# A change to a kernel

A Trainium2 kernel in raw Bass for eight cores. Each change is traced through the code before it is run; then its result is given, and at the end why.

## The inputs

From the reference program:

~~~python
kernel_name = 'mk_flamingo_gated_d2_seqx_r4_2a418d'
~~~

The reference program's inputs, by name, type and shape, before any split over the cores:

~~~text
x: float32 [8, 100, 256]
ctx_768: float32 [8, 361, 192]
mask_BxS2_bk0: bool [8, 361]
g_xattn: float32 [2]
g_ffn: float32 [2]
L0_xattn_Wq: float32 [256, 512]
L0_xattn_Wk: float32 [192, 512]
L0_xattn_Wv: float32 [192, 512]
L0_xattn_Wo: float32 [512, 256]
L0_xattn_bo: float32 [256]
L0_ffn_wf: float32 [256, 256]
L0_ffn_uf: float32 [256, 256]
L0_ffn_bf: float32 [256]
L0_ffn_wi: float32 [256, 256]
L0_ffn_ui: float32 [256, 256]
L0_ffn_bi: float32 [256]
L0_ffn_wc: float32 [256, 256]
L0_ffn_uc: float32 [256, 256]
L0_ffn_bc: float32 [256]
L0_ffn_wo: float32 [256, 256]
L0_ffn_uo: float32 [256, 256]
L0_ffn_bo: float32 [256]
L0_ffn_in_c: float32 [256]
L1_xattn_ln_x_g: float32 [192]
L1_xattn_ln_x_b: float32 [192]
L1_xattn_ln_l_g: float32 [256]
L1_xattn_ln_l_b: float32 [256]
L1_xattn_qn_g: float32 [64]
L1_xattn_kn_g: float32 [64]
L1_xattn_Wq: float32 [256, 256]
L1_xattn_Wkv: float32 [512, 192]
L1_xattn_Wlkv: float32 [512, 256]
L1_xattn_Wo: float32 [256, 256]
L1_xattn_bo: float32 [256]
L1_ffn_router_w: float32 [32, 256]
L1_ffn_router_bias: float32 [32]
L1_ffn_gate_w: float32 [32, 128, 256]
L1_ffn_up_w: float32 [32, 128, 256]
L1_ffn_down_w: float32 [32, 256, 128]
L1_ffn_sgate_w: float32 [512, 256]
L1_ffn_sup_w: float32 [512, 256]
L1_ffn_sdown_w: float32 [256, 512]
~~~

## The kernel

This version passes the check below. Parts that the changes do not touch are left out, as marked.

~~~python
import concourse.bass as bass
from concourse import mybir
from contextlib import ExitStack
NCORES = 8
NB = 8
S = 100
D = 256
KD = D // 128
C = 192
CR = C - 128
L = 361
LE = L + 1
LT = 3
LP = LT * 128
LR = L - 2 * 128
H0 = 8
H1 = 4
DH = 64
I0 = H0 * DH
I1 = H1 * DH
NK1 = LP + S
NE = 32
NSH = 4
GROUP = 4
NGROUPS = (NSH + NE) // GROUP
PART = GROUP * D
EARLY_GROUPS = 2
BIG = 1e30
HEADS0 = NB * H0
# ... lines 30 to 32 left out
class Jobs:
# ... lines 34 to 48 left out
    def bank(self, key):
        return self.banks[self.at[key]]
    def done(self, key):
        return self.at[key] + 1
# ... lines 53 to 58 left out
def build(nc, x, consts_in, ctx, ctx_t, mask, rows, w0, wo0, wffn, wlat, wctx, wo1, wrt, wmoe, ident_in, out):
    F = mybir.dt.float32
# ... lines 61 to 64 left out
    AX = mybir.AxisListType
    with ExitStack() as stack, ExitStack() as early, ExitStack() as late:
        def sb(name, shape, dt=F, where=stack):
            return where.enter_context(nc.sbuf_tensor(name, shape, dt))
# ... lines 69 to 74 left out
        gains = sb("gains", [128, 4])
        half_bias = sb("half_bias", [128, 4])
        qk_gain = sb("qk_gain", [128, 1])
# ... lines 78 to 81 left out
        onesb = sb("onesb", [1, S], BF16)
        mask8 = sb("mask8", [1, L], mybir.dt.uint8)
        maskb = sb("maskb", [1, NK1], BF16)
        bob = sb("bob", [S, 2, D])
        X = sb("X", [S, NB, D])
        Xo = sb("Xo", [S, D])
# ... lines 88 to 94 left out
        nmax = sb("nmax", [S, HEADS0 + H1])
        esum = sb("esum", [S, HEADS0 + H1])
# ... lines 97 to 109 left out
        Wlat = sb("Wlat", [128, KD, 3 * I1])
        Wctx = sb("Wctx", [128, 2, 2 * I1])
        Wo1 = sb("Wo1", [128, KD, D])
        Wrt = sb("Wrt", [128, KD, NE])
        kT1 = sb("kT1", [128, KD, NK1])
        V1 = sb("V1", [128, LT + 1, I1])
# ... lines 116 to 121 left out
        def chunks(ap, k):
            return ap.rearrange("p (k n) -> p k n", k=k)
        w_raw = [sb(f"w_raw{i}", [128, 3 * PART]) for i in range(EARLY_GROUPS)]
# ... lines 125 to 131 left out
        cval = in_slot1(LT * C, 2 * LP, 2)
        kraw = in_slot1(LT * C + 2 * LP, LT * I1, LT)
        ksq = in_slot1(LT * C + 2 * LP + LT * I1, LT * I1, LT)
# ... lines 135 to 149 left out
        zN = sb("zN", [S, D], F, late)
        zT = sb("zT", [128, KD, S], F, late)
        sqs = osb[:, 1, :]
        ssq = sb("ssq", [S, 2 * H1], F, late)
        rq = sb("rq", [S, 2 * H1], F, late)
        qkn = osb[:, 0, :]
        qT1 = sb("qT1", [128, KD, S], F, late)
        P1last = sb("P1last", [S, 512], F, late)
# ... lines 158 to 164 stand in the diff
        prob = sb("prob", [S, NE + 8], F, late)
        rest = sb("rest", [S, NE + 8], F, late)
        top = sb("top", [S, 8], F, late)
        w_tok = sb("w_tok", [S, NE], F, late)
        lmax = sb("lmax", [S, 1], F, late)
        lsum = sb("lsum", [S, 1], F, late)
        lrec = sb("lrec", [S, 1], F, late)
        sil = sb("sil", [128, 2, GROUP * S], F, late)
# ... lines 173 to 180 stand in the diff
                 "plink",
                 "tanh_g", "whi", "zeroed", "biased", "k_split", "q_split", "wv_split", "wo_split", "ct_high", "ct_split",
                 "st0", "rs0", "xn0", "st1", "rs1", "xn1",
                 "j1", "e1a", "e1v", "h1",
# ... lines 185 to 201 stand in the diff
        ld_wq = [sem("ld_wq0"), sem("ld_wq1")]
        ld_we = [sem(f"ld_we{g}") for g in range(NGROUPS)]
        def around0(p, place):
            b, c = divmod(p, H0 // 2)
            n = b + 1
            first = [[("v", b, 2)], [("xt", n), ("wo", b - 1)], [("v", n, 0), ("x1", b - 1)], [("k", n, 1)]]
            if b % 2 == 0:
                second = [[("k", b, 2), ("q", b, 1)], [("k", b, 3), ("gc", b - 2)], [("k", n, 0), ("gf", b - 1)]]
            else:
                second = [[("k", b, 2), ("gc", b - 2)], [("k", b, 3), ("k", n, 0)], [("q", n, 0), ("gf", b - 1)]]
            second.append([("v", n, 1), ("gi", b - 1), ("ot", b)])
            keys = [key for key in (second if place else first)[c] if 0 <= key[1] < NB and (key[0] not in ("xt", "q") or key[1] % 2 == 0)]
            if place == 1 and c < LT and b == 3:
                keys.append(("ct", c))
            if place == 1 and b == NB - 1:
                keys += [[("kv", 0)], [("kv", 1), ("kv", 2)], [], []][c]
# ... lines 218 to 224 stand in the diff
            if key[0] in ("wo", "ct"):
                return "dve"
            return "act" if key[0] in ("ot", "x1", "gf", "gi", "gc", "kv", "kt") else "both"
        J1 = Jobs([bank[i] for i in (4, 5, 0, 1, 6)], [bank[1], bank[6], bank[0]], [bank[i] for i in (4, 5, 3)],
                  [(key, left_by(key)) for key in BEFORE0 + FIRST0 + [k for p in range(HEADS0 // 2) for i in range(2) for k in around0(p, i)] + AFTER0])
        SBANK = [bank[2], bank[3]]
# ... lines 231 to 237 stand in the diff
        @block.sync
        def _(sp):
            def load_ct(b):
                s = b % 2
                if b >= 2:
                    sp.wait_ge(ct_split, b - 1)
                sp.dma_start(cT[:, s, :, :], chunks(ctx_t[b], KD)).then_inc(ld_ct[s], 16)
# ... lines 245 to 251 stand in the diff
            load_half(raw_k, 0, 0, ld_wk)
            load_half(raw_q, 2, 0, ld_wq)
            for i in range(2):
                sp.dma_start(raw_v[:, i * HALF:(i + 1) * HALF], w0[1, i]).then_inc(ld_wv, 16)
            load_half(raw_k, 0, 1, ld_wk)
            load_half(raw_q, 2, 1, ld_wq)
            load_ct(1)
            sp.dma_start(consts[:, :], consts_in).then_inc(ld_small, 16)
            sp.dma_start(bob[:, 0, :], rows[0:D].partition_broadcast(S)).then_inc(ld_small, 16)
            sp.dma_start(bob[:, 1, :], rows[2 * D:3 * D].partition_broadcast(S)).then_inc(ld_small, 16)
            sp.dma_start(bo_row[:, :], rows[D:2 * D].partition_broadcast(1)).then_inc(ld_small, 16)
            sp.dma_start(X[:, 2:NB, :], chunks(x[:, 2 * D:NB * D], NB - 2)).then_inc(ld_xrest, 16)
            load_ct(2)
            sp.dma_start(WF[:, :, :, :], wffn.rearrange("p (g k n) -> p g k n", g=8, k=KD)).then_inc(ld_wf, 16)
            sp.wait_ge(k_split, 2)
            sp.dma_start(raw_k, wo0).then_inc(ld_wo, 16)
            sp.dma_start(ctok, chunks(ctx, LT)).then_inc(ld_ctok, 16)
            sp.dma_start(Wctx[:, :, :], chunks(wctx, KD)).then_inc(ld_l1, 16)
            sp.dma_start(Wlat[:, :, :], chunks(wlat, KD)).then_inc(ld_l1, 16)
            sp.dma_start(Wo1[:, :, :], chunks(wo1, KD)).then_inc(ld_l1, 16)
            sp.dma_start(Wrt[:, :, :], chunks(wrt, KD)).then_inc(ld_l1, 16)
            sp.dma_start(mask8[:, :], mask).then_inc(ld_mask, 16)
            sp.wait_ge(q_split, 2)
            sp.wait_ge(wv_split, 1)
            sp.wait_ge(wo_split, 1)
# ... lines 277 to 288 stand in the diff
        @block.gpsimd
        def _(pool):
            chain = [0]
            def own_result(ins):
                chain[0] += 1
                ins.then_inc(plink, 1)
                pool.wait_ge(plink, chain[0])
            def power(dst, src, width):
                return pool.tensor_tensor(dst, src, nhalf[0:dst.shape[0], 0:width], ALU.pow)
            pool.memset(nhalf[:, :], -0.5).then_inc(init, 1)
            pool.memset(unit[:, :], 1.0).then_inc(init, 1)
            pool.memset(onesb[:, :], 1.0).then_inc(init, 1)
            pool.memset(twos[:, :], 2.0).then_inc(init, 1)
            def split_ct1():
# ... lines 303 to 305 left out
                pool.tensor_tensor(cTs[1][:, 1, :, :], cT[:, 1, :, :], cTs[0][:, 1, :, :].bitcast(F), ALU.subtract).then_inc(ct_split, 1)
            pool.wait_ge(init, 4)
            def power0(b):
                pool.wait_ge(st0, b + 1)
                power(RS[:, 0, b:b + 1], MV[:, 0, b, 1:2], 1).then_inc(rs0, 1)
            def power1(b):
                pool.wait_ge(st1, b + 1)
                power(RS[:, 1, b:b + 1], MV[:, 1, b, 1:2], 1).then_inc(rs1, 1)
            def choose(dst, src, b, done):
                width = src.shape[0]
                if b == 0:
                    pool.tensor_scalar(dst, src, ownb[0:width, 0:1], None, ALU.mult).then_inc(done, 1)
                else:
# ... lines 319 to 321 left out
                    part = scratch[0:width, 0:n]
                    if len(src.shape) == 3:
                        part = chunks(part, KD)
                    own_result(pool.tensor_scalar(part, src, ownb[0:width, b:b + 1], None, ALU.mult))
                    pool.wait_ge(done, b)
                    pool.tensor_tensor(dst, dst, part, ALU.add).then_inc(done, 1)
                    pool.wait_ge(done, b + 1)
            def choose_x(b):
                pool.wait_ge(e1v, J1.emptied(("wo", b))[1])
                choose(Xo[:, :], X[:, b, :], b, own_x)
            def choose_t(b):
                pool.wait_ge(e1a, J1.emptied(("x1", b))[1])
# ... lines 334 to 339 left out
            pool.tensor_tensor(W0H[CR:128, 1, 1, :], src[CR:128, 1, :], W0H[CR:128, 1, 1, :].bitcast(F), ALU.subtract).then_inc(wv_split, 1)
            pool.wait_ge(whi, 6)
            pool.wait_ge(q_split, 1)
            pool.tensor_tensor(Wq0L[:, :, 256:512], half_of(raw_q, 1), W0H[:, 2, :, 256:512].bitcast(F), ALU.subtract).then_inc(q_split, 1)
# ... lines 344 to 348 left out
            pool.tensor_tensor(halves[1], wide, halves[0].bitcast(F), ALU.subtract).then_inc(wo_split, 1)
            pool.wait_ge(ld_small, 16 * 4)
            for b in range(NB):
# ... lines 352 to 356 left out
                if b == 1:
                    pool.wait_ge(cst, 1)
                    power(rstdc[:, :], mvc[:, :, 1], LT).then_inc(crs, 1)
# ... lines 360 to 364 left out
                if b == 2:
                    pool.wait_ge(ld_mask, 16)
                    pool.memset(maskb[:, L:LP], -BIG).then_inc(mask_set, 1)
                    pool.memset(maskb[:, LP:NK1], 0.0).then_inc(mask_set, 1)
                    pool.tensor_scalar(maskb[:, 0:L], mask8[:, :], BIG, -BIG, ALU.mult, ALU.add).then_inc(mask_set, 1)
                if b == NB - 1:
                    pool.wait_ge(kss, 1)
                    own_result(power(rk[:, :], ssk[:, :], LT * H1))
                    view = kraw.rearrange("p t (h d) -> p t h d", d=DH)
                    for i in range(LT):
                        pool.tensor_tensor(view[:, i, :, :], view[:, i, :, :],
                                           rk[:, i * H1:(i + 1) * H1].unsqueeze(2).broadcast_to([128, H1, DH]), ALU.mult).then_inc(knd, 1)
            power1(NB - 1)
            choose_x(NB - 1)
# ... lines 379 to 386 stand in the diff
        def _(pe):
            E1 = {"act": e1a, "dve": e1v}
            def empty(key):
                before = J1.before(key)
                if before:
                    pe.wait_ge(E1[before[0]], before[1])
            def emptied(key):
                eng, n = J1.emptied(key)
# ... lines 395 to 424 left out
            def score0(p):
# ... lines 426 to 431 left out
                lo = b % 2 * S
# ... lines 433 to 440 left out
            def turn_rows(dst, src, n):
                for k in range(n):
                    m = pe.transpose(dst[:, k * S:(k + 1) * S], src[:, k * 128:(k + 1) * 128], ident[0:S, 0:S])
                return m
# ... lines 445 to 457 left out
            def gates(dst, b, g):
                if b == NB - 1:
                    return gates_of_x(dst, b, g)
                for i in range(KD):
                    part = dst[:, i * S:(i + 1) * S]
# ... lines 463 to 467 left out
            def beside(key):
# ... lines 469 to 528 left out
                elif name == "gc":
                    m = gates(dst, b, WC_)
                elif name == "ct":
                    pe.wait_ge(cnd, 1)
                    for k, r in ((0, 128), (1, CR)):
                        m = pe.transpose(dst[0:r, k * 128:(k + 1) * 128], ctok[:, b, k * 128:k * 128 + r], ident[:, :])
                elif name == "kv":
                    if b == 0:
# ... lines 537 to 543 stand in the diff
                        m = pe.transpose(dst[:, k * 128:(k + 1) * 128], kraw[:, b, k * 128:(k + 1) * 128], ident[:, :])
                m.then_inc(j1, 1)
            def keep_busy(n):
                for i in range(n):
                    pe.matmul(bank[3][0:S, :], P[:, 0, 0:S], P[:, 1, :], start=True, stop=True)
# ... lines 549 to 569 left out
            def keep_warm(n, free):
                for i in range(n):
                    pe.matmul(free[0:S, :], ident[:, 0:S], WF[:, 0, :, :], start=True, stop=True)
            for key in AFTER0:
                if key == ("x1", NB - 1):
                    pt_wait(HEADS0 - 2)
                    pt_wait(HEADS0 - 1)
                    pe.wait_ge(expd, HEADS0)
                    pe.wait_ge(celld, NB)
                    for last in AFTER0[-3:]:
                        gates_of_cell(last)
                beside(key)
            pe.wait_ge(expd, HEADS0)
            hx = bank[2][0:S, 0:D]
            pe.matmul(hx, twos[:, :], bo_row[:, :], start=True, stop=False)
# ... lines 585 to 625 stand in the diff
                    pe.wait_ge(v_a, 1)
# ... lines 627 to 645 stand in the diff
            pe.wait_ge(yt_v, 1)
            pe.wait_ge(yt_a, 1)
            for k in range(KD):
                m = pe.matmul(bank[2][0:S, 0:NE], yT[:, k, :], Wrt[:, k, :], start=k == 0, stop=k == KD - 1)
            m.then_inc(logd, 1)
            def gate_up(g):
                pe.wait_ge(ld_we[g], 16)
                for p, (dst, ready, left) in enumerate(((GATE[g % 2], gate_d, sild), (UP[g % 2], up_d, hidd))):
                    w = part(g, p)
                    if g >= 2:
                        pe.wait_ge(left, g - 1)
                    for e in range(GROUP):
                        for k in range(KD):
                            at = (k * GROUP + e) * 128
                            m = pe.matmul(dst[:, e * S:(e + 1) * S], w[:, at:at + 128], yT[:, k, :], start=k == 0, stop=k == KD - 1)
                    m.then_inc(ready, 1)
# ... lines 662 to 674 stand in the diff
            gate_up(0)
            gate_up(1)
            for g in range(NGROUPS):
                down(g)
                if g + 2 < NGROUPS:
                    gate_up(g + 2)
        @block.scalar
        def _(act):
            def job(key):
                act.wait_ge(j1, J1.done(key))
            def copy(dst, src, scale=1.0):
                return act.activation(dst, src, ACT.Copy, scale=scale)
# ... lines 687 to 691 left out
            def high_ct(b):
                s = b % 2
                act.wait_ge(ld_ct[s], 16 * (b // 2 + 1))
                act.wait_ge(j1, J1.done(("k", b - 2, H0 // 2 - 1)))
                copy(cTs[0][:, s, :, :], cT[:, s, :, :]).then_inc(ct_high, 1)
            def exps(g):
# ... lines 698 to 700 left out
                act.activation(P[:, g % 3, 0:L], SBANK[g % AHEAD][0:S, 0:L], ACT.Exp, bias=nmax[:, g:g + 1],
                               accum_out=esum[:, g:g + 1]).then_inc(expd, 1)
            def turned(g):
# ... lines 704 to 706 left out
                copy(PTs[:, g % 2, 0:LT * S], bank[4 + g % 2][:, 0:LT * S]).then_inc(pt_a, 1)
            def out_high(b):
                act.wait_ge(normed, b + 1)
                copy(oTh[:, b % 2, :, :], chunks(oT0[:, :], 4)).then_inc(oth, 1)
            def beside(key):
# ... lines 712 to 717 left out
                if name == "xt":
                    copy(xnT0[0][:, :, :], chunks(src[:, 0:4 * S], KD)).then_inc(h1, 1)
                elif name == "x1":
                    if b >= 2:
                        act.wait_ge(own_t, b - 1)
                    copy(xT2[:, s, :, :], chunks(src[:, 0:KD * S], KD), 2.0).then_inc(e1a, 1)
                elif name == "k":
                    if key[2] == 0 and b >= 2:
                        act.wait_ge(scored, H0 * (b - 1))
                    copy(kT0[0][:, s, key[2], :], src[:, 0:LE]).then_inc(h1, 1)
                elif name == "v":
                    if key[2] == 0 and b >= 2:
                        act.wait_ge(pvd, H0 * (b - 1))
                    copy(v0[:, s, key[2], :], src[:, :]).then_inc(e1a, 1)
                elif name == "q":
                    i = key[2] * 2
                    copy(qT0[0][:, b // 2 % 2, i:i + 2, :], chunks(src[:, 0:4 * S], 2), DH ** -0.5).then_inc(h1, 1)
                elif name == "ot":
                    copy(inverse_t[:, :], src[:, 0:4 * S]).then_inc(e1a, 1)
                elif name == "gf":
# ... lines 738 to 741 left out
                    m.then_inc(e1a, 1)
                elif name == "gi":
                    for i in range(KD):
                        m = act.activation(gate_fi[:, KD + i, :], src[:, i * S:(i + 1) * S], ACT.Tanh, bias=half_bias[:, KD + i:KD + i + 1], scale=0.25)
                    m.then_inc(e1a, 1)
                elif name == "gc":
                    for i in range(KD):
                        m = act.activation(gate_c[:, i, :], src[:, i * S:(i + 1) * S], ACT.Tanh, bias=colv[:, BC + i:BC + i + 1], scale=0.5)
# ... lines 750 to 757 stand in the diff
            act.wait_ge(ld_ct[0], 16)
            high(cTs[0][:, 0, :, :], cT[:, 0, :, :])
            high_half(0, raw_k, 0, ld_wk)
            high_half(2, raw_q, 0, ld_wq)
            for key in BEFORE0[1:]:
                if key == ("q", 0, 0):
                    act.wait_ge(ld_wv, 32)
                    high(W0H[:, 1, :, :], chunks(raw_v, KD))
# ... lines 766 to 774 left out
            act.activation(gains[:, :], rowb[:, 0:4], ACT.Tanh).then_inc(tanh_g, 1)
# ... lines 776 to 787 left out
                if c == 2 and b + 2 < NB:
                    high_ct(b + 2)
            out_high(NB - 1)
            for key in AFTER0:
# ... lines 792 to 815 stand in the diff
            act.activation(logit[:, :], logit[:, :], ACT.Exp).then_inc(lexp, 1)
            def gated(g):
                act.wait_ge(gate_d, g + 1)
                if g >= 2:
                    act.wait_ge(hidd, g - 1)
                act.activation(sil[:, g % 2, :], GATE[g % 2][:, 0:GROUP * S], ACT.Silu).then_inc(sild, 1)
            for g in range(NGROUPS):
                gated(g)
        @block.vector
        def _(dve):
            chain = [0]
            def own_result(ins):
                chain[0] += 1
                ins.then_inc(link, 1)
                dve.wait_ge(link, chain[0])
            def job(key):
                dve.wait_ge(j1, J1.done(key))
            def stats(src, p, b, done):
# ... lines 834 to 836 left out
                if p == 2:
                    dve.tensor_scalar(mv[:, 1:2], mv[:, 1:2], 1.0 + 1e-5, 1e-10, ALU.mult, ALU.add).then_inc(done, 1)
                else:
                    dve.tensor_scalar(mv[:, 1:2], mv[:, 1:2], 1e-5, None, ALU.add).then_inc(done, 1)
            def standardise(dst, src, p, b):
                return dve.tensor_scalar(dst, src, MV[:, p, b, 0:1], RS[:, p, b:b + 1], ALU.subtract, ALU.mult)
            def low(key, dst, src, hi):
                dve.wait_ge(h1, J1.high[key])
                return dve.tensor_tensor(dst, src, hi.bitcast(F), ALU.subtract)
            def low_part(dst, src, hi, n, done):
                dve.wait_ge(whi, n)
                dve.tensor_tensor(dst, src, hi.bitcast(F), ALU.subtract).then_inc(done, 1)
            dve.memset(P[:, :, :], 0.0).then_inc(zeroed, 1)
            def low_half_k(i, n):
# ... lines 851 to 854 left out
                dve.tensor_tensor(W0H[CR:128, 0, 1, cols], src[CR:128, 1, :], W0H[CR:128, 0, 1, cols].bitcast(F), ALU.subtract).then_inc(k_split, 1)
# ... lines 856 to 858 left out
            def low_ct(b):
# ... lines 860 to 862 left out
                dve.tensor_tensor(cTs[1][:, s, :, :], cT[:, s, :, :], cTs[0][:, s, :, :].bitcast(F), ALU.subtract).then_inc(ct_split, 1)
# ... lines 864 to 866 left out
            def maximum(g):
                dve.wait_ge(scored, g + 1)
                dve.tensor_reduce(nmax[:, g:g + 1], SBANK[g % AHEAD][0:S, 0:L], AX.X, ALU.max, negate=True).then_inc(maxed, 1)
            def turned(g):
# ... lines 871 to 873 left out
                dve.tensor_copy(PTs[:, g % 2, 0:LT * S], bank[4 + g % 2][:, 0:LT * S]).then_inc(pt_v, 1)
            def sums_inverted(b):
# ... lines 876 to 878 left out
                dve.tensor_copy(inverse[:, :].rearrange("p (h d) -> p h d", d=DH),
                                esum[:, g0:g0 + H0].unsqueeze(2).broadcast_to([S, H0, DH])).then_inc(recd, 1)
            def beside(key):
# ... lines 882 to 886 left out
                if name == "xt":
                    low(key, xnT0[1][:, :, :], chunks(src[:, 0:4 * S], KD), xnT0[0][:, :, :]).then_inc(e1v, 1)
# ... lines 889 to 891 left out
                elif name == "v":
                    job(key)
                    dve.tensor_copy(v0[0:LR, s, LT - 1, :], src[0:LR, :]).then_inc(e1v, 1)
                elif name == "q":
                    i = key[2] * 2
                    dve.wait_ge(h1, J1.high[key])
                    dve.scalar_tensor_tensor(out=qT0[1][:, b // 2 % 2, i:i + 2, :].rearrange("p k n -> p (k n)"), in0=src[:, 0:4 * S],
                                             scalar=DH ** -0.5, in1=qT0[0][:, b // 2 % 2, i:i + 2, :].bitcast(F).rearrange("p k n -> p (k n)"),
                                             op0=ALU.mult, op1=ALU.subtract).then_inc(e1v, 1)
                elif name == "wo":
                    job(key)
                    dve.scalar_tensor_tensor(out=X[:, b, :], in0=src[0:S, 0:D], scalar=gains[0:S, 0:1], in1=X[:, b, :],
                                             op0=ALU.mult, op1=ALU.add).then_inc(e1v, 1)
                    dve.wait_ge(e1v, J1.emptied(key)[1])
# ... lines 906 to 911 left out
            def normalise(b):
                dve.wait_ge(e1a, J1.emptied(("ot", b))[1])
                dve.wait_ge(pvd, (b + 1) * H0)
                dve.tensor_tensor(oT0[:, :], bank[7][:, 0:4 * S], inverse_t[:, :], ALU.mult).then_inc(normed, 1)
            def out_low(b):
                dve.wait_ge(normed, b + 1)
                dve.wait_ge(oth, b + 1)
                dve.tensor_tensor(oTl[:, b % 2, :, :], chunks(oT0[:, :], 4), oTh[:, b % 2, :, :].bitcast(F), ALU.subtract).then_inc(otl, 1)
            def new_cell(t):
                s = t % 2
                dve.wait_ge(e1a, J1.emptied(("gc", t))[1])
# ... lines 923 to 926 left out
                dve.scalar_tensor_tensor(out=cell2[:, 1 - s, :, :], in0=kept[:, :, :], scalar=0.5, in1=entered[:, :, :],
                                         op0=ALU.mult, op1=ALU.add).then_inc(celld, 1)
            def x1_norm(b):
                dve.wait_ge(rs1, b + 1)
                standardise(XN1[:, b % 2, :], X[:, b, :], 1, b).then_inc(xn1, 1)
# ... lines 932 to 934 left out
            for b in range(2):
                dve.wait_ge(rs0, b + 1)
                standardise(XN0[:, b, :], X[:, b, :], 0, b).then_inc(xn0, 1)
# ... lines 938 to 948 left out
            for p in range(HEADS0 // 2):
# ... lines 950 to 971 left out
                if c == 1 and b == 0:
                    dve.wait_ge(tanh_g, 1)
                    dve.tensor_scalar(half_bias[:, :], colv[:, BF:BF + 4], 0.5, None, ALU.mult).then_inc(biased, 1)
                    dve.tensor_scalar(qk_gain[:, :], colv[:, QN_G:QN_G + 1], colv[:, KN_G:KN_G + 1], DH ** -0.5, ALU.mult, ALU.mult)
                    dve.tensor_scalar(cell2[:, 0, :, :], colv[:, IN_C:IN_C + KD].unsqueeze(2).broadcast_to([128, KD, S]), 2.0, None, ALU.mult).then_inc(celld, 1)
# ... lines 977 to 981 left out
                if c == 0 and b == 1:
# ... lines 983 to 989 left out
                    dve.tensor_scalar(mvc[:, :, 1], mvc[:, :, 1], 1e-5, None, ALU.add).then_inc(cst, 1)
# ... lines 991 to 995 left out
                if c == 2 and b == NB - 1:
                    dve.wait_ge(e1a, J1.emptied(("kv", LT - 1))[1])
                    own_result(dve.tensor_reduce(ssk[:, :], ksq.rearrange("p t (h d) -> p t h d", d=DH), AX.X, ALU.add))
                    dve.tensor_scalar(ssk[:, :], ssk[:, :], 1.0 / DH, 1e-16, ALU.mult, ALU.max).then_inc(kss, 1)
# ... lines 1000 to 1003 left out
                if c >= 2 and ahead:
                    n = b + c
                    dve.wait_ge(rs0, n + 1)
                    standardise(XN0[:, n % 2, :], X[:, n, :], 0, n).then_inc(xn0, 1)
# ... lines 1008 to 1021 left out
            dve.wait_ge(thd, 1)
            dve.memset(P1last[:, NK1:512], 0.0)
            own_result(dve.scalar_tensor_tensor(out=Xo[:, :], in0=th[:, :], scalar=gains[0:S, 2:3], in1=Xo[:, :], op0=ALU.mult, op1=ALU.add))
            stats(Xo[:, :], 2, 0, st2)
            dve.wait_ge(rs2, 1)
            standardise(zN[:, :], Xo[:, :], 2, 0).then_inc(z2d, 1)
            dve.wait_ge(z2d, 1)
            own_result(dve.tensor_tensor(Xo[:, :], Xo[:, :], bob[:, 1, :], ALU.add))
# ... lines 1030 to 1060 stand in the diff
            dve.wait_ge(ytd, 1)
            dve.tensor_copy(yT[:, 0, :], YT[0][:, 0:S]).then_inc(yt_v, 1)
            def hidden(g):
# ... lines 1064 to 1078 stand in the diff
            own_result(dve.tensor_tensor(logit[:, :], bank[2][0:S, 0:NE], rowb[0:S, 4:ROWS], ALU.add))
            own_result(dve.tensor_reduce(lmax[:, :], logit[:, :], AX.X, ALU.max))
            dve.tensor_scalar(logit[:, :], logit[:, :], lmax[:, 0:1], None, ALU.subtract).then_inc(lsub, 1)
            own_result(dve.memset(prob[:, NE:NE + 8], -1.0))
            dve.wait_ge(lexp, 1)
            own_result(dve.tensor_reduce(lsum[:, :], logit[:, :], AX.X, ALU.add))
            own_result(dve.reciprocal(lrec[:, :], lsum[:, :]))
            own_result(dve.tensor_scalar(prob[:, 0:NE], logit[:, :], lrec[:, 0:1], None, ALU.mult))
            own_result(dve.max(top[:, :], prob[:, 0:NE]))
            own_result(dve.memset(top[:, 4:8], -1.0))
            own_result(dve.match_replace(rest[:, :], in_to_replace=top[:, :], in_values=prob[:, :], imm_value=0.0))
            own_result(dve.tensor_tensor(logit[:, :], prob[:, 0:NE], rest[:, 0:NE], ALU.subtract))
            own_result(dve.tensor_reduce(lsum[:, :], logit[:, :], AX.X, ALU.add))
            own_result(dve.tensor_scalar(lsum[:, :], lsum[:, :], 1e-12, None, ALU.max))
            own_result(dve.reciprocal(lrec[:, :], lsum[:, :]))
            dve.tensor_scalar(w_tok[:, :], logit[:, :], lrec[:, 0:1], gains[0:S, 3:4], ALU.mult, ALU.mult).then_inc(w_done, 1)
            dve.wait_ge(w_done, 1)
            hidden(0)
# ... lines 1097 to 1106 stand in the diff
    import concourse.bacc as bacc
    from concourse.bass_utils import run_bass_kernel_spmd as run
    a = {k: np.asarray(v) for k, v in inputs.items()}
    def pad(v):
        return np.concatenate([v, np.zeros(128 * KD - v.shape[0], v.dtype)]).reshape(KD, 128)
    def twice(w):
# ... lines 1113 to 1121 stand in the diff
                           pad(a["L0_ffn_bf"]), pad(a["L0_ffn_bi"]), pad(a["L0_ffn_bc"])])
    def by_partition(w):
        return w.reshape(-1, 128, w.shape[1]).transpose(1, 0, 2).reshape(128, -1)
    def halves(w):
        return np.stack([by_partition(w[:, i * 256:(i + 1) * 256]) for i in range(2)])
    def for_all(v):
        return np.repeat(v[None, :], 128, 0)
    shared = {
# ... lines 1130 to 1150 left out
    shared = {"in_" + k: np.ascontiguousarray(v) for k, v in shared.items()}
# ... lines 1152 to 1157 left out
~~~

## The check

Each version is built for the chip and then run in the instruction-level simulator with its race detector on. The run must end, and the outputs must be finite and agree with the reference within bounds. A version can fail by a data race, a semaphore race, a deadlock, NaN or inf, wrong values, a read of memory that it has not written, or a refusal by the build. The simulator fills memory that was never written with NaN and refuses most reads of bytes that still belong to an earlier tile.

## Change 1, to the kernel above

~~~diff
--- before.py
+++ after.py
@@ -158,7 +158,6 @@
         PT1late = sb("PT1late", [128, 2, 4 * S], F, late)
         P1 = [P[:, h, :] for h in range(H1 - 1)] + [P1last[:, :]]
         PT1 = [PTs[:, h, :] for h in range(2)] + [PT1late[:, h, :] for h in range(2)]
-        o1 = sb("o1", [S, I1], F, late)
         o1T = sb("o1T", [128, KD, S], F, late)
         yT = sb("yT", [128, KD, S], F, late)
         logit = sb("logit", [S, NE], F, late)
@@ -173,8 +172,9 @@
         hid = PTs
         late.close()
         bank = [stack.enter_context(nc.psum_tensor(f"bank{i}", [128, 512], F)) for i in range(8)]
+        SLOT = [0] + list(range(2, NGROUPS)) + [1]
         def part(g, p):
-            return w_raw[g][:, p * PART:(p + 1) * PART]
+            return w_raw[SLOT[g]][:, p * PART:(p + 1) * PART]
         names = ["ld_x", "ld_xrest", "ld_small", "ld_wv", "ld_wo", "ld_ctok", "ld_l1", "ld_wf", "ld_mask", "stored",
                  "init",
                  "link",
@@ -185,17 +185,16 @@
                  "scored", "maxed", "expd", "ptd", "pt_a", "pt_v", "pvd", "recd", "normed", "oth", "otl",
                  "celld", "own_x", "own_t",
                  "cst", "crs", "cnd", "kss", "knd", "mask_set",
-                 "hx_done", "thd", "st2", "rs2", "z2d", "ztd", "zt_a", "zt_v", "qkd", "vd", "sqd", "qss", "rqd", "qknd",
-                 "qktd", "qt_v", "kt_a", "v_a", "scored1", "maxed1", "expd1", "ptd1", "pt1_a", "pt1_v", "pvd1", "normed1",
-                 "otd1", "ot_v", "ot_a", "wod1", "st3", "rs3", "y3d", "ytd", "yt_v", "yt_a",
+                 "hx_done", "thd", "st2", "rs2", "z2d", "ztd", "zt_a", "zt_v", "qkd", "vd", "sqd", "qss", "rqd", "qknd", "qtd", "vcd", "vc_a",
+                 "qktd", "qt_a", "kt_a", "v_a", "scored1", "maxed1", "expd1", "ptd1", "pt1_a", "pt1_v", "pvd1", "ot_a", "wod1", "st3", "rs3", "y3d", "ytd", "yt_v", "yt_a",
                  "logd", "lsub", "lexp", "w_done",
                  "gate_d", "up_d", "sild", "hidd", "downd", "summed"]
         sems = {n: sem(n) for n in names}
         (ld_x, ld_xrest, ld_small, ld_wv, ld_wo, ld_ctok, ld_l1, ld_wf, ld_mask, stored, init, link, plink,
          tanh_g, whi, zeroed, biased, k_split, q_split, wv_split, wo_split, ct_high, ct_split, st0, rs0, xn0, st1, rs1, xn1, j1, e1a, e1v, h1,
          scored, maxed, expd, ptd, pt_a, pt_v, pvd, recd, normed, oth, otl, celld, own_x, own_t, cst, crs, cnd, kss, knd, mask_set,
-         hx_done, thd, st2, rs2, z2d, ztd, zt_a, zt_v, qkd, vd, sqd, qss, rqd, qknd, qktd, qt_v, kt_a, v_a,
-         scored1, maxed1, expd1, ptd1, pt1_a, pt1_v, pvd1, normed1, otd1, ot_v, ot_a, wod1, st3, rs3, y3d, ytd, yt_v, yt_a,
+         hx_done, thd, st2, rs2, z2d, ztd, zt_a, zt_v, qkd, vd, sqd, qss, rqd, qknd, qtd, vcd, vc_a, qktd, qt_a, kt_a, v_a,
+         scored1, maxed1, expd1, ptd1, pt1_a, pt1_v, pvd1, ot_a, wod1, st3, rs3, y3d, ytd, yt_v, yt_a,
          logd, lsub, lexp, w_done, gate_d, up_d, sild, hidd, downd, summed) = (sems[n] for n in names)
         ld_ct = [sem("ld_ct0"), sem("ld_ct1")]
         ld_wk = [sem("ld_wk0"), sem("ld_wk1")]
@@ -218,7 +217,7 @@
             return keys
         BEFORE0 = [("xt", 0), ("k", 0, 0), ("q", 0, 0)]
         FIRST0 = [("k", 0, 1), ("v", 0, 0), ("v", 0, 1)]
-        AFTER0 = [("gc", NB - 2), ("wo", NB - 1)] + [("kt", i) for i in range(LT)] + [(n, NB - 1) for n in ("x1", "gf", "gi", "gc")]
+        AFTER0 = [("gc", NB - 2), ("kt", 0), ("kt", 1), ("wo", NB - 1), ("kt", 2)] + [(n, NB - 1) for n in ("x1", "gf", "gi", "gc")]
         def left_by(key):
             if key[0] == "v":
                 return "dve" if key[2] == LT - 1 else "act"
@@ -231,7 +230,8 @@
         AHEAD = len(SBANK)
         SB1 = [bank[2], bank[3], bank[0], bank[1]]
         PB1 = [bank[4], bank[5], bank[6], bank[7]]
-        ZT, OT, YT = [bank[3], bank[0]], [bank[3], bank[4]], [bank[1], bank[3]]
+        ZT, YT = [bank[5], bank[7]], [bank[1], bank[3]]
+        OB1, WB1 = [bank[2], bank[5]], [bank[0], bank[1], bank[3], bank[4]]
         GATE, UP, DOWN = [bank[4], bank[5]], [bank[6], bank[7]], [bank[0], bank[1], bank[2], bank[3]]
         SUMS = 1 + NE
         block = stack.enter_context(nc.Block())
@@ -245,7 +245,7 @@
             def load_half(slot, g, i, done):
                 sp.dma_start(slot[:, i * HALF:(i + 1) * HALF], w0[g, i]).then_inc(done[i], 16)
             def load_group(g):
-                sp.dma_start(w_raw[g][:, :], wmoe[g, :, :]).then_inc(ld_we[g], 16)
+                sp.dma_start(w_raw[SLOT[g]][:, :], wmoe[g, :, :]).then_inc(ld_we[g], 16)
             sp.dma_start(X[:, 0:2, :], chunks(x[:, 0:2 * D], 2)).then_inc(ld_x, 16)
             sp.dma_start(ident[:, :], ident_in).then_inc(ld_x, 16)
             load_ct(0)
@@ -277,12 +277,13 @@
             load_group(0)
             for b in range(3, NB):
                 load_ct(b)
-            sp.wait_ge(j1, J1.done(("kt", LT - 1)))
-            load_group(1)
             sp.wait_ge(pvd, HEADS0)
             sp.wait_ge(j1, J1.done(("wo", NB - 1)))
-            for g in range(EARLY_GROUPS, NGROUPS):
+            for g in range(1, NGROUPS - 1):
                 load_group(g)
+            sp.wait_ge(j1, J1.done(("kt", LT - 1)))
+            sp.wait_ge(vcd, LT)
+            load_group(NGROUPS - 1)
             sp.wait_ge(summed, SUMS)
             sp.dma_start(out, Xo[:, :]).then_inc(stored, 16)
             sp.wait_ge(stored, 16)
@@ -379,8 +380,10 @@
             choose_t(NB - 1)
             pool.wait_ge(st2, 1)
             power(RS[:, 2, 0:1], MV[:, 2, 0, 1:2], 1).then_inc(rs2, 1)
-            pool.wait_ge(qss, 1)
-            power(rq[:, :], ssq[:, :], 2 * H1).then_inc(rqd, 1)
+            for i in range(2):
+                part = slice(i * H1, (i + 1) * H1)
+                pool.wait_ge(qss, i + 1)
+                power(rq[:, part], ssq[:, part], H1).then_inc(rqd, 1)
             pool.wait_ge(st3, 1)
             power(RS[:, 3, 0:1], MV[:, 3, 0, 1:2], 1).then_inc(rs3, 1)
         @block.tensor
@@ -537,7 +540,7 @@
                         pe.wait_ge(ld_l1, 64)
                     emptied(("ct", b))
                     for k, r in ((0, 128), (1, CR)):
-                        m = pe.matmul(dst[:, :], cval[0:r, k, b * 128:(b + 1) * 128], Wctx[0:r, k, :], start=k == 0, stop=k == 1)
+                        m = pe.matmul(dst[:, 0:I1], cval[0:r, k, b * 128:(b + 1) * 128], Wctx[0:r, k, 0:I1], start=k == 0, stop=k == 1)
                 elif name == "kt":
                     pe.wait_ge(knd, LT)
                     for k in range(KD):
@@ -585,41 +588,63 @@
             pe.wait_ge(own_t, NB)
             for k in range(KD):
                 pe.matmul(hx, xT2o[:, k, :], WF[:, WO_, k, :], start=False, stop=False)
+            def mask_to(h):
+                pe.matmul(SB1[h][0:S, 0:NK1], onesb[:, :], maskb[:, :], start=True, stop=False)
+            def context_values(i):
+                dst = (bank[6], bank[6], bank[4])[i][:, i % 2 * I1:(i % 2 + 1) * I1]
+                for k, r in ((0, 128), (1, CR)):
+                    m = pe.matmul(dst, cval[0:r, k, i * 128:(i + 1) * 128], Wctx[0:r, k, I1:2 * I1], start=k == 0, stop=k == 1)
+                m.then_inc(vcd, 1)
+            pe.wait_ge(mask_set, 3)
+            mask_to(2)
+            mask_to(3)
+            context_values(0)
             pe.wait_ge(celld, NB + 1)
             for k in range(KD):
                 m = pe.matmul(hx, cell2[:, NB % 2, k, :], WF[:, UO_, k, :], start=False, stop=k == KD - 1)
             m.then_inc(hx_done, 1)
-            keep_warm(3, bank[6])
+            context_values(1)
+            context_values(2)
+            keep_warm(1, bank[5])
             def turn_to(dsts, src):
                 for k, dst in enumerate(dsts):
                     m = pe.transpose(dst[:, 0:S], src[:, k * 128:(k + 1) * 128], ident[0:S, 0:S])
                 return m
             pe.wait_ge(z2d, 1)
             turn_to(ZT, zN).then_inc(ztd, 1)
+            pe.wait_ge(thd, 1)
+            mask_to(0)
+            mask_to(1)
             pe.wait_ge(zt_v, 1)
             pe.wait_ge(zt_a, 1)
+            def of_latents(dst, lo):
+                for k in range(KD):
+                    m = pe.matmul(dst[0:S, 0:I1], zT[:, k, :], Wlat[:, k, lo:lo + I1], start=k == 0, stop=k == KD - 1)
+                return m
             pe.wait_ge(normed, NB)
             pt_wait(HEADS0 - 2)
             pt_wait(HEADS0 - 1)
-            for k in range(KD):
-                m = pe.matmul(bank[4][0:S, :], zT[:, k, :], Wlat[:, k, 0:2 * I1], start=k == 0, stop=k == KD - 1)
-            m.then_inc(qkd, 1)
-            for k in range(KD):
-                m = pe.matmul(bank[5][0:S, 0:I1], zT[:, k, :], Wlat[:, k, 2 * I1:3 * I1], start=k == 0, stop=k == KD - 1)
-            m.then_inc(vd, 1)
-            pe.wait_ge(mask_set, 3)
-            pe.wait_ge(thd, 1)
-            for h in range(H1):
-                pe.matmul(SB1[h][0:S, 0:NK1], onesb[:, :], maskb[:, :], start=True, stop=False)
-            keep_warm(2, bank[6])
+            pe.wait_ge(vc_a, 2)
+            of_latents(bank[4], I1).then_inc(qkd, 1)
+            for i in range(KD):
+                for k in range(KD):
+                    m = pe.matmul(bank[6][:, i * S:(i + 1) * S], Wlat[:, k, i * 128:(i + 1) * 128], zT[:, k, :], start=k == 0, stop=k == KD - 1)
+            m.then_inc(qtd, 1)
+            of_latents(bank[7], 0).then_inc(qkd, 1)
+            def score1(h, lo, n):
+                o = DH * (h % 2)
+                return pe.matmul(SB1[h][0:S, lo:lo + n], qT1[o:o + DH, h // 2, :], kT1[o:o + DH, h // 2, lo:lo + n], start=False, stop=lo > 0)
+            pe.wait_ge(qt_a, 1)
+            score1(0, 0, LP)
+            score1(1, 0, LP)
             pe.wait_ge(qknd, 1)
-            turn_rows(bank[6], qkn[:, 0:I1], KD)
-            turn_rows(bank[7], qkn[:, I1:2 * I1], KD).then_inc(qktd, 1)
-            pe.wait_ge(qt_v, 1)
+            turn_rows(bank[4][:, I1:512], qkn[:, 0:I1], KD).then_inc(qktd, 1)
+            score1(2, 0, LP)
+            score1(3, 0, LP)
             pe.wait_ge(kt_a, 1)
             for h in range(H1):
-                o = DH * (h % 2)
-                pe.matmul(SB1[h][0:S, 0:NK1], qT1[o:o + DH, h // 2, :], kT1[o:o + DH, h // 2, :], start=False, stop=True).then_inc(scored1, 1)
+                score1(h, LP, S).then_inc(scored1, 1)
+            of_latents(bank[5], 2 * I1).then_inc(vd, 1)
             for h in range(H1):
                 pe.wait_ge(expd1, h + 1)
                 if h == 1:
@@ -627,19 +652,25 @@
                 for i in range(4):
                     m = pe.transpose(PB1[h][:, i * S:(i + 1) * S], P1[h][:, i * 128:(i + 1) * 128], ident[0:S, 0:S])
                 m.then_inc(ptd1, 1)
-            for h in range(H1):
-                pe.wait_ge(pt1_v if h % 2 else pt1_a, h // 2 + 1)
+            def values1(c):
+                pe.wait_ge(pt1_v, c + 1)
+                pe.wait_ge(pt1_a, c + 1)
                 for i, k in enumerate((128, 128, 128, S)):
-                    m = pe.matmul(bank[2][0:S, h * DH:(h + 1) * DH], PT1[h][0:k, i * S:(i + 1) * S], V1[0:k, i, h * DH:(h + 1) * DH],
-                                  start=i == 0, stop=i == 3)
-            m.then_inc(pvd1, 1)
-            pe.wait_ge(normed1, 1)
-            turn_to(OT, o1).then_inc(otd1, 1)
-            pe.wait_ge(ot_v, 1)
-            pe.wait_ge(ot_a, 1)
-            for k in range(KD):
-                m = pe.matmul(bank[0][0:S, 0:D], o1T[:, k, :], Wo1[:, k, :], start=k == 0, stop=k == KD - 1)
-            m.then_inc(wod1, 1)
+                    for e in range(2):
+                        h = 2 * c + e
+                        m = pe.matmul(OB1[c][e * DH:(e + 1) * DH, 0:S], V1[0:k, i, h * DH:(h + 1) * DH], PT1[h][0:k, i * S:(i + 1) * S],
+                                      start=i == 0, stop=i == 3)
+                        if i == 3:
+                            m.then_inc(pvd1, 1)
+            def out1(c):
+                pe.wait_ge(ot_a, c + 1)
+                for h in (2 * c, 2 * c + 1):
+                    o = DH * (h % 2)
+                    pe.matmul(WB1[h][0:S, 0:D], o1T[o:o + DH, c, :], Wo1[o:o + DH, c, :], start=True, stop=True).then_inc(wod1, 1)
+            values1(0)
+            values1(1)
+            out1(0)
+            out1(1)
             keep_warm(3, bank[6])
             pe.wait_ge(y3d, 1)
             turn_to(YT, zN).then_inc(ytd, 1)
@@ -662,13 +693,14 @@
             def down(g):
                 w = part(g, 2)
                 pe.wait_ge(hidd, g + 1)
+                shared = g == NGROUPS - 1
                 for e in range(GROUP):
-                    if g:
-                        pe.wait_ge(summed, 1 if g == 1 else 1 + (g - 2) * GROUP + e + 1)
-                    dst = DOWN[e if g else 0]
+                    if g and not (shared and e):
+                        pe.wait_ge(summed, (g - 1) * GROUP + e + 1)
+                    dst = DOWN[0 if shared else e]
                     m = pe.matmul(dst[0:S, 0:D], hid[:, g % 2, e * S:(e + 1) * S], w[:, e * D:(e + 1) * D],
-                                  start=g > 0 or e == 0, stop=g > 0 or e == GROUP - 1)
-                    if g or e == GROUP - 1:
+                                  start=not shared or e == 0, stop=not shared or e == GROUP - 1)
+                    if not shared or e == GROUP - 1:
                         m.then_inc(downd, 1)
             pe.wait_ge(pt1_a, 2)
             pe.wait_ge(pt1_v, 2)
@@ -750,8 +782,7 @@
                     m.then_inc(e1a, 1)
                 elif name == "kv":
                     copy(kraw[:, b, :], src[:, 0:I1])
-                    act.activation(ksq[:, b, :], src[:, 0:I1], ACT.Square)
-                    copy(V1[:, b, :], src[:, I1:2 * I1]).then_inc(e1a, 1)
+                    act.activation(ksq[:, b, :], src[:, 0:I1], ACT.Square).then_inc(e1a, 1)
                 elif name == "kt":
                     copy(kT1[:, :, b * 128:(b + 1) * 128], chunks(src[:, 0:D], KD)).then_inc(e1a, 1)
             beside(BEFORE0[0])
@@ -792,24 +823,37 @@
                 beside(key)
             act.wait_ge(hx_done, 1)
             act.activation(th[:, :], bank[2][0:S, 0:D], ACT.Tanh, scale=0.5).then_inc(thd, 1)
+            act.wait_ge(vcd, 2)
+            copy(V1[:, 0:2, :], chunks(bank[6][:, :], 2)).then_inc(vc_a, 1)
+            act.wait_ge(vcd, 3)
+            copy(V1[:, 2, :], bank[4][:, 0:I1]).then_inc(vc_a, 1)
             act.wait_ge(ztd, 1)
             act.activation(zT[:, 1, :], ZT[1][:, 0:S], ACT.Identity, bias=colv[:, LNL_B + 1:LNL_B + 2],
                            scale=colv[:, LNL_G + 1:LNL_G + 2]).then_inc(zt_a, 1)
             act.wait_ge(qkd, 1)
-            act.activation(sqs, bank[4][0:S, :], ACT.Square).then_inc(sqd, 1)
+            act.activation(sqs[:, 0:I1], bank[4][0:S, 0:I1], ACT.Square).then_inc(sqd, 1)
+            act.wait_ge(qtd, 1)
+            act.activation(qT1[:, :, :], chunks(bank[6][:, 0:KD * S], KD), ACT.Identity, scale=qk_gain[:, 0:1]).then_inc(qt_a, 1)
+            act.wait_ge(qkd, 2)
+            act.activation(sqs[:, I1:2 * I1], bank[7][0:S, 0:I1], ACT.Square).then_inc(sqd, 1)
+            act.wait_ge(qktd, 1)
+            copy(kT1[:, :, LP:NK1], chunks(bank[4][:, I1:I1 + KD * S], KD)).then_inc(kt_a, 1)
+            def exps1(h):
+                g = HEADS0 + h
+                act.wait_ge(maxed1, h + 1)
+                act.activation(P1[h][:, 0:NK1], SB1[h][0:S, 0:NK1], ACT.Exp, bias=nmax[:, g:g + 1], scale=rq[:, H1 + h:H1 + h + 1],
+                               accum_out=esum[:, g:g + 1]).then_inc(expd1, 1)
+            exps1(0)
             act.wait_ge(vd, 1)
             copy(V1[0:S, LT, :], bank[5][0:S, 0:I1]).then_inc(v_a, 1)
-            act.wait_ge(qktd, 1)
-            copy(kT1[:, :, LP:NK1], chunks(bank[7][:, 0:KD * S], KD)).then_inc(kt_a, 1)
-            for h in range(H1):
-                g = HEADS0 + h
-                act.wait_ge(maxed1, h + 1)
-                act.activation(P1[h][:, 0:NK1], SB1[h][0:S, 0:NK1], ACT.Exp, bias=nmax[:, g:g + 1], accum_out=esum[:, g:g + 1]).then_inc(expd1, 1)
-            for h in (0, 2):
+            for h in range(1, H1):
+                exps1(h)
+            for h in (1, 2):
                 act.wait_ge(ptd1, h + 1)
                 copy(PT1[h], PB1[h][:, 0:4 * S]).then_inc(pt1_a, 1)
-            act.wait_ge(otd1, 1)
-            copy(o1T[:, 1, :], OT[1][:, 0:S]).then_inc(ot_a, 1)
+            for c in range(2):
+                act.wait_ge(pvd1, 2 * c + 2)
+                copy(o1T[:, c, :], OB1[c][:, 0:S]).then_inc(ot_a, 1)
             act.wait_ge(ytd, 1)
             copy(yT[:, 1, :], YT[1][:, 0:S]).then_inc(yt_a, 1)
             act.wait_ge(lsub, 1)
@@ -1030,31 +1074,32 @@
             dve.wait_ge(ztd, 1)
             dve.tensor_scalar(zT[:, 0, :], ZT[0][:, 0:S], colv[:, LNL_G:LNL_G + 1], colv[:, LNL_B:LNL_B + 1], ALU.mult, ALU.add).then_inc(zt_v, 1)
             heads = dict(d=DH)
-            dve.wait_ge(sqd, 1)
-            own_result(dve.tensor_reduce(ssq[:, :], sqs.rearrange("p (h d) -> p h d", **heads), AX.X, ALU.add))
-            dve.tensor_scalar(ssq[:, :], ssq[:, :], 1.0 / DH, 1e-16, ALU.mult, ALU.max).then_inc(qss, 1)
+            for i in range(2):
+                part = slice(i * H1, (i + 1) * H1)
+                dve.wait_ge(sqd, i + 1)
+                own_result(dve.tensor_reduce(ssq[:, part], sqs[:, i * I1:(i + 1) * I1].rearrange("p (h d) -> p h d", **heads), AX.X, ALU.add))
+                dve.tensor_scalar(ssq[:, part], ssq[:, part], 1.0 / DH, 1e-16, ALU.mult, ALU.max).then_inc(qss, 1)
             dve.wait_ge(rqd, 1)
             dve.wait_ge(qkd, 1)
-            dve.tensor_tensor(qkn.rearrange("p (h d) -> p h d", **heads), bank[4][0:S, :].rearrange("p (h d) -> p h d", **heads),
-                              rq[:, :].unsqueeze(2).broadcast_to([S, 2 * H1, DH]), ALU.mult).then_inc(qknd, 1)
-            dve.wait_ge(qktd, 1)
-            dve.tensor_scalar(qT1[:, :, :], chunks(bank[6][:, 0:KD * S], KD), qk_gain[:, 0:1], None, ALU.mult).then_inc(qt_v, 1)
+            dve.tensor_tensor(qkn[:, 0:I1].rearrange("p (h d) -> p h d", **heads), bank[4][0:S, 0:I1].rearrange("p (h d) -> p h d", **heads),
+                              rq[:, 0:H1].unsqueeze(2).broadcast_to([S, H1, DH]), ALU.mult).then_inc(qknd, 1)
+            dve.wait_ge(rqd, 2)
             for h in range(H1):
                 g = HEADS0 + h
                 dve.wait_ge(scored1, h + 1)
-                dve.tensor_reduce(nmax[:, g:g + 1], SB1[h][0:S, 0:NK1], AX.X, ALU.max, negate=True).then_inc(maxed1, 1)
-            for h in (1, 3):
-                dve.wait_ge(ptd1, h + 1)
-                dve.tensor_copy(PT1[h], PB1[h][:, 0:4 * S]).then_inc(pt1_v, 1)
+                own_result(dve.tensor_reduce(nmax[:, g:g + 1], SB1[h][0:S, 0:NK1], AX.X, ALU.max, negate=True))
+                dve.tensor_tensor(nmax[:, g:g + 1], nmax[:, g:g + 1], rq[:, H1 + h:H1 + h + 1], ALU.mult).then_inc(maxed1, 1)
+            dve.wait_ge(ptd1, 1)
+            dve.tensor_copy(PT1[0], PB1[0][:, 0:4 * S]).then_inc(pt1_v, 1)
             dve.wait_ge(expd1, H1)
             own_result(dve.reciprocal(esum[:, HEADS0:HEADS0 + H1], esum[:, HEADS0:HEADS0 + H1]))
-            dve.wait_ge(pvd1, 1)
-            dve.tensor_tensor(o1[:, :].rearrange("p (h d) -> p h d", **heads), bank[2][0:S, 0:I1].rearrange("p (h d) -> p h d", **heads),
-                              esum[:, HEADS0:HEADS0 + H1].unsqueeze(2).broadcast_to([S, H1, DH]), ALU.mult).then_inc(normed1, 1)
-            dve.wait_ge(otd1, 1)
-            dve.tensor_copy(o1T[:, 0, :], OT[0][:, 0:S]).then_inc(ot_v, 1)
-            dve.wait_ge(wod1, 1)
-            own_result(dve.scalar_tensor_tensor(out=Xo[:, :], in0=bank[0][0:S, 0:D], scalar=gains[0:S, 1:2], in1=Xo[:, :], op0=ALU.mult, op1=ALU.add))
+            own_result(dve.tensor_scalar(esum[:, HEADS0:HEADS0 + H1], esum[:, HEADS0:HEADS0 + H1], gains[0:S, 1:2], None, ALU.mult))
+            dve.wait_ge(ptd1, 4)
+            dve.tensor_copy(PT1[3], PB1[3][:, 0:4 * S]).then_inc(pt1_v, 1)
+            for h in range(H1):
+                dve.wait_ge(wod1, h + 1)
+                own_result(dve.scalar_tensor_tensor(out=Xo[:, :], in0=WB1[h][0:S, 0:D], scalar=esum[:, HEADS0 + h:HEADS0 + h + 1], in1=Xo[:, :],
+                                                    op0=ALU.mult, op1=ALU.add))
             stats(Xo[:, :], 3, 0, st3)
             dve.wait_ge(rs3, 1)
             standardise(zN[:, :], Xo[:, :], 3, 0).then_inc(y3d, 1)
@@ -1064,15 +1109,17 @@
                 dve.wait_ge(sild, g + 1)
                 dve.wait_ge(up_d, g + 1)
                 if g >= 2:
-                    dve.wait_ge(downd, 1 + (g - 2) * GROUP)
+                    dve.wait_ge(downd, (g - 1) * GROUP)
                 dve.tensor_tensor(hid[:, g % 2, :], UP[g % 2][:, 0:GROUP * S], sil[:, g % 2, :], ALU.mult).then_inc(hidd, 1)
             def add_shared():
-                dve.wait_ge(downd, 1)
+                dve.wait_ge(downd, SUMS)
+                dve.wait_ge(summed, NE)
                 dve.scalar_tensor_tensor(out=Xo[:, :], in0=DOWN[0][0:S, 0:D], scalar=gains[0:S, 3:4], in1=Xo[:, :],
                                          op0=ALU.mult, op1=ALU.add).then_inc(summed, 1)
             def add_expert(r):
-                dve.wait_ge(downd, 1 + r + 1)
-                dve.wait_ge(summed, 1 + r)
+                dve.wait_ge(downd, r + 1)
+                if r:
+                    dve.wait_ge(summed, r)
                 dve.scalar_tensor_tensor(out=Xo[:, :], in0=DOWN[r % GROUP][0:S, 0:D], scalar=w_tok[:, r:r + 1], in1=Xo[:, :],
                                          op0=ALU.mult, op1=ALU.add).then_inc(summed, 1)
             dve.wait_ge(logd, 1)
@@ -1097,10 +1144,10 @@
             for g in range(NGROUPS):
                 if g + 1 < NGROUPS:
                     hidden(g + 1)
-                if g == 0:
+                if g == NGROUPS - 1:
                     add_shared()
                 else:
-                    for r in range((g - 1) * GROUP, g * GROUP):
+                    for r in range(g * GROUP, (g + 1) * GROUP):
                         add_expert(r)
 def kernel(**inputs):
     import numpy as np
@@ -1113,9 +1160,9 @@
         return np.concatenate([w, w[128:]])
     def by_group(w):
         return w.reshape(NGROUPS, GROUP, 128, KD, 128).transpose(0, 4, 3, 1, 2).reshape(NGROUPS, 128, PART)
-    gate_w = np.concatenate([a["L1_ffn_sgate_w"].reshape(NSH, 128, D), a["L1_ffn_gate_w"]])
-    up_w = np.concatenate([a["L1_ffn_sup_w"].reshape(NSH, 128, D), a["L1_ffn_up_w"]])
-    down_w = np.concatenate([a["L1_ffn_sdown_w"].reshape(D, NSH, 128).transpose(1, 0, 2), a["L1_ffn_down_w"]])
+    gate_w = np.concatenate([a["L1_ffn_gate_w"], a["L1_ffn_sgate_w"].reshape(NSH, 128, D)])
+    up_w = np.concatenate([a["L1_ffn_up_w"], a["L1_ffn_sup_w"].reshape(NSH, 128, D)])
+    down_w = np.concatenate([a["L1_ffn_down_w"], a["L1_ffn_sdown_w"].reshape(D, NSH, 128).transpose(1, 0, 2)])
     down_w = down_w.reshape(NGROUPS, GROUP, D, 128).transpose(0, 3, 1, 2).reshape(NGROUPS, 128, PART)
     cols = np.concatenate([pad(a["L1_xattn_ln_x_g"]), pad(a["L1_xattn_ln_x_b"]), pad(a["L1_xattn_ln_l_g"]), pad(a["L1_xattn_ln_l_b"]),
                            np.tile(a["L1_xattn_qn_g"], 2)[None], np.tile(a["L1_xattn_kn_g"], 2)[None], pad(a["L0_ffn_in_c"]),
~~~

### Trace

1. The hunks, in order.
- `o1` is dropped.
- `SLOT` remaps groups to `w_raw`.
- Semaphores: out go `normed1`, `otd1`, `ot_v`, `qt_v`; in come `qtd`, `vcd`, `vc_a`, `qt_a`.
- `AFTER0` is reordered.
- `ZT` becomes banks 5,7; `OB1` is banks 2,5; `WB1` is banks 0,1,3,4.
- Sync: later load order and waits.
- Pool: `rq` in two halves.
- PE: `kv` writes only keys; `context_values` (banks 6,6,4), `mask_to`, `of_latents`, split `score1`, `values1`, `out1`, `down`.
- Act: V1 copies, `qT1`, `exps1` with a scale, `o1T`.
- Vector: half reductions, scaled maxima, per-head output sums, MoE counts.
- Host: experts first, shared group last.

2. Slots. NGROUPS = 36/4 = 9, so `SLOT` = 0,2,3,4,5,6,7,8,1, a permutation used by both `load_group` and `part`. The `names` list and the tuple agree around `qknd, qtd, vcd, vc_a, qktd, qt_a` and `pvd1, ot_a, wod1`. Four names leave and four enter.

3. Is slot 1 (`cval`, `kraw`, `ksq`) still read when group 8 lands? `sp.wait_ge(j1, J1.done(("kt", LT - 1)))` covers the `kraw` transposes. `vcd >= 3` covers the last reads of `cval`. The `ksq` reduction precedes `kss`, then `knd`, then `kt`. Closed.

4. Slots 2 to 8 no longer wait for `kt` 2. Their aliasing declarations are left out. What does the lost wait release? PE work on `kraw` and `ident`: `kraw` is in slot 1, `ident` is on `stack`. `knd` is still implied, because `kt` 0 and 1 now precede `wo` 7 on PE. The Vector read for `wo` 7 touches X and gains, both used later. `pvd >= 64` and `wo` 7 remain. No printed access is exposed.

5. Can the `AFTER0` order deadlock? `kt` 0 needs `knd` 3, which pool gives after `kss`, before `power1(NB - 1)` and `choose_x(NB - 1)`. `kss` comes at c=2, b=7, which does not need `wo` 7. Act walks the same list, and `AFTER0[-3:]` is still gf, gi, gc. The `Jobs` counts derive from the list. No cycle appears.

6. Early use of banks 0, 1 and 6. `mask_to(2)`, `mask_to(3)` and `context_values(0)` run after `pe.wait_ge(own_t, NB)`. Pool reaches that only after `choose_x(7)` (Vector emptied `wo` 7) and `choose_t(7)` (act emptied x1 7), so earlier readers are done. Banks 4 and 5 are touched only after `celld >= NB + 1`, whose Vector step waits for gc 7 on act, after gf and gi. `maskb` is covered by `mask_set >= 3`.

7. Context values. i=0 fills bank 6 columns 0:256, i=1 256:512, i=2 bank 4 0:256. The second `start` clears bits over bank 6, but the Trainium skill's PSUM page says that only bits are cleared, not data, and the first group is complete. Act copies `chunks(bank[6][:, :], 2)` as [128,2,256] after `vcd` 2, and bank 4 after `vcd` 3. PE overwrites both only after `vc_a >= 2`.

8. Latents. ZT uses banks 5 and 7; bank 7's reader `normalise` precedes `z2d` on Vector, through `normed` and `otl`. Keys go to bank 4, `qT` to bank 6 columns 0:100 and 100:200, natural queries to bank 7 after `zt_a`. PE issues all three before waiting on `qt_a`, so Vector's wait for `sqd` 2 before `qknd` cannot stall. Act's order is square 1, `qT1`, square 2, then `qktd`, matching PE.

9. Does act read `qk_gain` unsynchronised? It was written with no increment at c=1, b=0, but the following `cell2` operation and many later Vector increments reach PE through `celld`, then `hx_done`, then act. Pool's `rq[:, 4:8]` reaches act through `rqd` 2 and `maxed1`. Ordered.

10. Arithmetic. Keys take `rq[:, 0:4]`; queries stay raw times `qk_gain`. `nmax` becomes -max·rq, and the Exp uses `scale=rq`. Since rq is positive, the exponent is rq·(score − max), equal to the old one. The mask of -1e30 times rq gives 0; with the 1e-16 clamp rq is at most 1e8, giving 1e38, still finite. The in-place product is preceded by `own_result`.

11. Score accumulation. For h=0, the mask covers columns 0:484 with start; scores add 0:384, then 384:484, with no further start. No other write enters banks 2,3,0,1 meanwhile: `thd` precedes masks 0 and 1, and the transposes go to bank 4 columns 256:456. Only the second score has `stop=True`; is 0:384 unfinished? The PSUM page says that on hardware `last_mm` has no observable effect, and that hardware allows a synchronised mid-group read. `scored1` follows both pieces on PE, whose matmuls complete in order.

12. P transposes. Bank 4 is free by `kt_a`, bank 5 by `v_a` before h=1, bank 6 by `qt_a`, bank 7 by the square behind `sqd` 2, ahead of `maxed1`. Vector makes PT1[0] and PT1[3]; act makes PT1[1] and PT1[2]. `values1(0)` needs both counts 1, `values1(1)` both counts 2, which matches.

13. `values1` opens two interleaved groups in one bank: does head 1's start wipe head 0's partial sum? Outputs lie at partitions 0:64 and 64:128 with M=64, so quadrants 0-1 and 2-3. The PSUM page makes groups in different quadrants independent. `pvd1` reaches 2 and 4; act waits 2c+2. OB1[0]=bank 2 is free after `expd1` 4, OB1[1]=bank 5 after `pt1_a` 2.

14. `out1`: head h pairs `o1T[o:o+64, c]` with the same Wo1 rows c·128+o = 64h. Lhs and rhs start at equal partitions, and heads of different row tiles get different banks. Vector adds WB1[h] times gain/esum, with `own_result` after each link. `wod1` counts 1 to 4. Bank 4 for h=3 was released by `pt1_v`.

15. MoE. g=0 writes banks 0 to 3 unguarded by `summed`: logits in bank 2 and YT bank 1 are read by Vector before `hidd` 1, and bank 3 by `yt_a`. Middle, g=4, e=2: it waits for `summed` 15, expert 14 on bank 2. Last, g=8, e=0: it waits for 29, expert 28 on bank 0; the other e accumulate there. `downd` ends at 33 = SUMS, and `add_shared` also waits for `summed` 32. `hidden(8)` waits for `downd` 28, the end of `down(6)`. `hidden(g+1)` needs `gate_up(g+1)`, issued before `down(g)`, so no cycle. The host order puts experts in groups 0 to 7 and shared in 8.

16. Forecast. Every new bank, buffer and count closes on a printed line. The riskiest new access is the paired open groups of `values1` in one bank, closed by the disjoint quadrants of `OB1[c][e * DH:(e + 1) * DH, 0:S]`. The remaining doubt is the unseen aliasing behind slots 2 to 8. A pass is expected.

Verdict before the run: it passes the check (chance of passing: 84 in 100).

### Result

The version passed the check.

## Why change 1 passed

A near version failed with a data race:

~~~text
PsumBankConflict: PSUM bank conflict (core 0): Activation READ(bank2) and the earlier PE WRITE(bank2) both use PSUM bank 2, partitions 0-31, and nothing orders them: the earlier instruction is PE instruction #1398 and engine Activation is only synchronized with PE instructions through #1391.
Prior Instruction I-2235 :  PE Matmult out=[dt.float32@bank2_set+100:[[512, 64], [1, 100]]] in=[dt.float32@PT1late_set+300:[[800, 100], [1, 100]], dt.float32@V1_set+896:[[1024, 100], [1, 64]]] start_tensor_calc=False stop_tensor_calc=True tile_size=(128, 64) tile_position=(0, 0)  update:S[pvd1]++1
[cut]
~~~

From that version to this one:

~~~diff
--- before.py
+++ after.py
@@ -232,5 +232,5 @@
         PB1 = [bank[4], bank[5], bank[6], bank[7]]
         ZT, YT = [bank[5], bank[7]], [bank[1], bank[3]]
-        WB1 = [bank[0], bank[1], bank[3], bank[4]]
+        OB1, WB1 = [bank[2], bank[5]], [bank[0], bank[1], bank[3], bank[4]]
         GATE, UP, DOWN = [bank[4], bank[5]], [bank[6], bank[7]], [bank[0], bank[1], bank[2], bank[3]]
         SUMS = 1 + NE
@@ -659,5 +659,5 @@
                     for e in range(2):
                         h = 2 * c + e
-                        m = pe.matmul(bank[2][e * DH:(e + 1) * DH, c * S:(c + 1) * S], V1[0:k, i, h * DH:(h + 1) * DH], PT1[h][0:k, i * S:(i + 1) * S],
+                        m = pe.matmul(OB1[c][e * DH:(e + 1) * DH, 0:S], V1[0:k, i, h * DH:(h + 1) * DH], PT1[h][0:k, i * S:(i + 1) * S],
                                       start=i == 0, stop=i == 3)
                         if i == 3:
@@ -854,5 +854,5 @@
             for c in range(2):
                 act.wait_ge(pvd1, 2 * c + 2)
-                copy(o1T[:, c, :], bank[2][:, c * S:(c + 1) * S]).then_inc(ot_a, 1)
+                copy(o1T[:, c, :], OB1[c][:, 0:S]).then_inc(ot_a, 1)
             act.wait_ge(ytd, 1)
             copy(yT[:, 1, :], YT[1][:, 0:S]).then_inc(yt_a, 1)
~~~

The place that could most easily have broken is the hand-over of the attention output from PE to act. Act copies pair c=0 after `act.wait_ge(pvd1, 2 * c + 2)`, that is `pvd1` 2, while PE goes straight on to `values1(1)`, which nothing holds back for that copy.

This version keeps the two apart by bank: `OB1, WB1 = [bank[2], bank[5]], ...`. Pair 0 is written and read in bank 2, pair 1 in bank 5, so PE's second pair and act's first copy never share a bank. Each copy waits for both heads of its own pair.

The near version put both pairs in `bank[2]` at columns `c * S:(c + 1) * S`. Its message names act's read of bank 2 and PE's earlier matmul at `bank2_set+100` with `PT1late_set+300`, which is head 2, the first head of pair 1; act was ordered only through #1391. Columns 0:100 and 100:200 are disjoint, but the rule, in the message and in the Trainium skill's PSUM page, is bank by quadrant, whatever the address.

Bank 5 is free by then: `V1[0:S, LT, :]` has been copied out (`v_a`), and `copy(PT1[h], PB1[h]...)` for h=1 gives the `pt1_a` that `values1` waits for.

The trace in hindsight. The forecast was right. Step 13 decided it: OB1 is bank 2 for pair 0 and bank 5 for pair 1, with act waiting for `pvd1` 2 and 4. Step 13 put its weight on the has_written bits of the two open groups and never asked whether act's copy of pair 0 meets PE's writes of pair 1, the hazard the near version shows; its bank facts answer it all the same. Steps 4, 5 and 9 lean partly on left-out lines: the aliasing of slots 2 to 8, the `Jobs` counts and Vector increments in the loop. The pass settles those doubts for the simulator; a chip run is not run.

To carry over. When one engine drains the first part of a PSUM result while PE goes on to the next part without waiting, check that the two parts lie in different banks or quadrants; disjoint columns of one bank do not separate them.
